# A change to a kernel

A Trainium2 kernel in raw Bass. Each change is traced through the code before it is run; then its result is given, and at the end why.

## The inputs

From the reference program:

~~~python
kernel_name = 'mk_adaln_ffn_d1_seqx_r4_bf0c65'
~~~

The reference program's inputs, by name, type and shape:

~~~text
x: float32 [32, 64, 1024]
cond_128: float32 [32, 128]
fside_S_0: float32 [64]
L0_cond_weight: float32 [64, 16, 9]
L0_cond_c_weight: float32 [64, 128]
L0_ffn_A_w: float32 [512, 1024]
L0_ffn_B_w: float32 [1024, 512]
L0_ffn_Wq_w: float32 [16, 1024]
L0_ffn_keys: float32 [64, 16]
~~~

## The kernel

This version passes the check below. Lines that stand in the diff are not repeated here, as marked.

~~~python
from contextlib import ExitStack
import concourse.bass as bass
from concourse import mybir
ALU = mybir.AluOpType
ACT = mybir.ActivationFunctionType
F32 = mybir.dt.float32
F32R = mybir.dt.float32r
P = 128
# ... lines 9 to 20 stand in the diff
JQ = J + RD
HB = JQ // 2
E = 64
RANK = 8
JC = J // P
D = 128
SMALL_CW, SMALL_C, SMALL_B, SMALL_K = 0, 64, 96, 100
SMALL = 164
def adaln_ffn(nc, x_blocks, x_rows, conv_w, a_wq, b_w, small, out):
    with ExitStack() as ctx:
        def sb(name, shape, dt=F32):
            return ctx.enter_context(nc.sbuf_tensor(name, shape, dt))
        def ps(name, shape):
            return ctx.enter_context(nc.psum_tensor(name, shape, F32))
# ... lines 35 to 49 stand in the diff
        h_lo = sb("h_lo", [P, 2, R, P], F32R)
# ... lines 51 to 57 stand in the diff
        cw = sb("cw", [P, 2 * NG, R, CI])
        u = sb("u", [P, 2 * NG, 32])
        z_g = sb("z_g", [P, 2, J])
        zt_hi = sb("zt_hi", [P, 2, JC, P], F32R)
        zt_lo = sb("zt_lo", [P, 2, JC, P], F32R)
        q_s = sb("q_s", [P, P])
        q_t = sb("q_t", [P, P])
        sc = sb("sc", [P, E])
        sc_a = sb("sc_a", [P, E])
        sc_b = sb("sc_b", [P, E])
        top_a = sb("top_a", [P, 8])
        top_b = sb("top_b", [P, 8])
        neg_max = sb("neg_max", [P, 1])
        e_all = sb("e_all", [P, E])
# ... lines 72 to 82 stand in the diff
        s_ident = sem("s_ident")
        s_w = [sem(f"s_w{k}") for k in range(2)]
        s_x0 = [sem(f"s_x0{g}") for g in range(NG)]
        s_x1 = [sem(f"s_x1{g}") for g in range(NG)]
        s_xb = [sem(f"s_xb{k}") for k in range(XB)]
        s_xn = [sem(f"s_xn{k}") for k in range(XN)]
        s_a = [sem(f"s_a{r}") for r in range(R)]
        s_b = [sem(f"s_b{c}") for c in range(JC)]
        s_small = sem("s_small")
        s_st = [sem(f"s_st{k}") for k in range(XN)]
        s_whi = sem("s_whi")
# ... lines 94 to 100 stand in the diff
        s_hhi = sem("s_hhi")
        s_hlo = sem("s_hlo")
        s_ahi = sem("s_ahi")
        s_alo = sem("s_alo")
        s_bhi = sem("s_bhi")
        s_blo = sem("s_blo")
        s_cw = sem("s_cw")
        s_up = sem("s_up")
        s_u = sem("s_u")
        s_zq = sem("s_zq")
        s_z = sem("s_z")
        s_q = sem("s_q")
        s_qz = sem("s_qz")
        s_ahd = sem("s_ahd")
        s_qtp = sem("s_qtp")
        s_qt = sem("s_qt")
        s_scp = sem("s_scp")
        s_nm = sem("s_nm")
        s_e = sem("s_e")
        s_dve = sem("s_dve")
        s_alone = sem("s_alone")
        s_zg = sem("s_zg")
        s_ztp = sem("s_ztp")
        s_zthi = sem("s_zthi")
        s_ztlo = sem("s_ztlo")
        s_out = sem("s_out")
        s_added = sem("s_added")
        block = ctx.enter_context(nc.Block())
        STEPS = 7
        A_DVE = (5, 7)
# ... lines 131 to 147 stand in the diff
            if t == NT - 1:
                return ((p_out[:, 0, :], 0, 512), (p_out[:, 1, 0:256], 512, 768), (p_z[:, 0, 0:256], 768, 1024))
            return ((p_out[:, 0, :], 0, 512), (p_out[:, 1, :], 512, 1024))
        @block.sync
        def _(sp):
            def load_blocks(t):
# ... lines 154 to 163 stand in the diff
                    sp.wait_ge(s_added, 2 * t + k + 1)
# ... lines 165 to 173 stand in the diff
            load_blocks(3)
            for c in range(JC):
# ... lines 176 to 185 stand in the diff
                    load_rows(i + 1)
            store(NT - 2)
            store(NT - 1)
            for k in range(XN):
                last = NT - XN + k
                sp.wait_ge(s_st[k], 32 * (last // XN) + 16 * len(parts(last)))
        @block.gpsimd
        def _(pool):
            nc.gpsimd.memset(ones[:], 1.0).then_inc(s_ones, 1)
            nc.gpsimd.memset(ident[:], 0.0).then_inc(s_iz, 1)
            nc.gpsimd.memset(q_s[:], 0.0).then_inc(s_qz, 1)
            pool.wait_ge(s_iz, 1)
            nc.gpsimd.affine_select(out=ident[:], in_=ident[:], compare_op=ALU.not_equal, fill=1.0, base=0,
                                    pattern=[[-1, P]], channel_multiplier=1).then_inc(s_ident, 1)
# ... lines 200 to 224 stand in the diff
                    act.wait_ge(s_u, 1)
                if t >= 2:
# ... lines 227 to 235 stand in the diff
                    act.wait_ge(s_z, t - 1)
                high(h_hi[:, t % 2], h_t[:], s_hhi)
            def split_a(r):
                act.wait_ge(s_a[r], 16)
                high(a_hi[:, r, :], a_raw[:, r, :], s_ahi)
            def split_b(c):
                act.wait_ge(s_b[c], 16)
                high(b_hi[:, c, :], b_raw[:, c, :], s_bhi)
            def split_z(t):
                act.wait_ge(s_ztp, t + 1)
                if t >= 2:
                    act.wait_ge(s_out, 2 * (t - 1))
                high(zt_hi[:, t % 2], p_t[:].rearrange("j (c t) -> j c t", c=JC), s_zthi)
            def take_q(i):
                act.wait_ge(s_zq, i + 1)
                if i == 0:
                    act.wait_ge(s_qz, 1)
                if i >= 1:
                    act.wait_ge(s_qtp, i)
# ... lines 255 to 261 stand in the diff
            act.dma_start(sm[:], small).then_inc(s_small, 16)
            split_w(0)
            split_x(0, 0)
            split_x(0, 1)
            split_x(1, 0)
            split_x(1, 1)
            add_u(0, 0)
            add_u(0, 1)
            split_x(2)
            split_h(0)
            for r in A_ACT:
                split_a(r)
            add_u(1, 0)
            add_u(1, 1)
            split_x(3)
            add_u(2, 0)
            add_u(2, 1)
            take_q(0)
            copy_q(0)
            split_h(1)
            add_u(3, 0)
            add_u(3, 1)
            exp(0)
            split_x(4)
            split_b(0)
            split_h(2)
            take_q(1)
            split_b(1)
            copy_q(1)
            split_b(2)
# ... lines 292 to 337 stand in the diff
                        pe.wait_ge(s_hhi, t + 1)
                        if t == 1:
                            pe.wait_ge(s_hc, 2 * NG)
                        if t == 2:
                            pe.wait_ge(s_zg, 2)
                        if t >= 3:
                            pe.wait_ge(s_zg, 2 * t)
                    if k == 1 and 1 in banks:
                        pe.wait_ge(s_hlo, t + 1)
                h, a = ((h_hi, a_hi), (h_lo, a_hi), (h_hi, a_lo))[k]
                for r in chunks:
                    if t == 0 and k == 0:
                        pe.wait_ge(*a_hi_done(r))
                    if t == 0 and k == 2:
                        pe.wait_ge(s_alo, r + 1)
                    for b in banks:
                        mm = nc.tensor.matmul(z_bank(t, b)[:, 0:HB], h[:, t % 2, r, :], a[:, r, b * HB:(b + 1) * HB],
                                              start=k == 0 and r == 0, stop=k == 2 and r == R - 1)
                        if k == 2 and r == R - 1:
                            mm.then_inc(s_zq if b else s_z, 1)
            def turn_q(i):
                pe.wait_ge(s_q, i + 1)
                if i >= 1:
# ... lines 361 to 372 stand in the diff
                    mm = nc.tensor.transpose(p_t[:, c * P:(c + 1) * P], z_g[:, t % 2, c * P:(c + 1) * P], ident[:])
                mm.then_inc(s_ztp, 1)
            def out_part(t, k):
                dst, start, stop = parts(t)[k]
                cols = slice(start, stop)
                if k == 0:
                    pe.wait_ge(s_zthi, t + 1)
                    pe.wait_ge(s_ztlo, t + 1)
                if k < 2 and t >= 1:
                    pe.wait_ge(s_added, 2 * (t - 1) + k + 1)
                if t == 0:
                    pe.wait_ge(s_zg, 4)
                for c in range(JC):
                    if t == 0 and k == 0:
                        pe.wait_ge(s_bhi, c + 1)
                        pe.wait_ge(s_blo, c + 1)
                    nc.tensor.matmul(dst, zt_hi[:, t % 2, c, :], b_hi[:, c, cols], start=c == 0, stop=False)
                    nc.tensor.matmul(dst, zt_hi[:, t % 2, c, :], b_lo[:, c, cols], start=False, stop=False)
                    mm = nc.tensor.matmul(dst, zt_lo[:, t % 2, c, :], b_hi[:, c, cols], start=False, stop=c == JC - 1)
# ... lines 392 to 412 stand in the diff
            z_product(2, 0, (1,), range(R))
            turn_q(1)
# ... lines 415 to 431 stand in the diff
                    z_product(i, k, (1,), range(R))
                z_product(i, 0, (0,), range(R))
                z_product(i, 1, (0,), range(R // 2))
                turn_q(i)
                z_product(i, 1, (0,), range(R // 2, R))
# ... lines 437 to 444 stand in the diff
            turn_z(NT - 1)
            out_part(NT - 2, 0)
            out_part(NT - 2, 1)
            out_part(NT - 1, 0)
            out_part(NT - 1, 1)
            out_part(NT - 1, 2)
        @block.vector
        def _(dve):
            def low(dst, src, hi, s):
# ... lines 454 to 467 stand in the diff
                nc.vector.transpose(h_rows[:, :, :, g, :],
                                    h_c[:, t % 2, g].rearrange("q n (k c) -> q n k c", c=CI)).then_inc(s_tr, 1)
            def split_h(t):
                dve.wait_ge(s_hhi, t + 1)
                low(h_lo[:, t % 2], h_t[:], h_hi[:, t % 2], s_hlo)
            def split_a(r):
                dve.wait_ge(*a_hi_done(r))
                low(a_lo[:, r, :], a_raw[:, r, :], a_hi[:, r, :], s_alo)
            def round_a(r):
                dve.wait_ge(s_a[r], 16)
                nc.vector.tensor_copy(a_hi[:, r, :], a_raw[:, r, :]).then_inc(s_ahd, 1)
            def split_b(c):
                dve.wait_ge(s_bhi, c + 1)
                low(b_lo[:, c, :], b_raw[:, c, :], b_hi[:, c, :], s_blo)
            def split_z(t):
                dve.wait_ge(s_zthi, t + 1)
# ... lines 484 to 490 stand in the diff
                step(i, n)
                dve.sem_inc(s_alone, 1)
            def choose(i):
                step_alone(i, 1)
                nc.vector.max(top_a[:], sc[:]).then_inc(s_dve, 1)
                step(i, 2)
                nc.vector.tensor_scalar(neg_max[:], top_a[:, 0:1], -1.0, None, ALU.mult).then_inc(s_nm, 1)
                nc.vector.match_replace(sc_a[:], top_a[:], sc[:], TAKEN).then_inc(s_dve, 1)
                step_alone(i, 3)
                nc.vector.max(top_b[:], sc_a[:]).then_inc(s_dve, 1)
                step_alone(i, 4)
                nc.vector.match_replace(sc_b[:], top_b[:], sc_a[:], TAKEN).then_inc(s_dve, 1)
            def weigh(i):
                step(i, 5)
                dve.wait_ge(s_e, i + 1)
                nc.vector.scalar_tensor_tensor(out=e_top[:], in0=sc_b[:], scalar=TAKEN, in1=e_all[:],
                                               op0=ALU.is_equal, op1=ALU.mult, accum_out=e_sum[:]).then_inc(s_dve, 1)
                step(i, 6)
                nc.vector.reciprocal(e_inv[:], e_sum[:]).then_inc(s_dve, 1)
            def gate(i):
                step(i, 7)
                if i >= 2:
                    dve.wait_ge(s_ztp, i - 1)
                dve.wait_ge(s_z, i + 1)
                for k, lo, hi in ((1, HB, J), (0, 0, HB)):
                    es = slice(lo // RANK, hi // RANK)
                    nc.vector.scalar_tensor_tensor(
                        out=z_g[:, i % 2, lo:hi].rearrange("t (e k) -> t e k", k=RANK),
                        in0=z_bank(i, k)[:, 0:hi - lo].rearrange("t (e k) -> t e k", k=RANK), scalar=e_inv[:, 0:1],
                        in1=e_top[:, es].unsqueeze(2).to_broadcast([P, es.stop - es.start, RANK]),
                        op0=ALU.mult, op1=ALU.mult).then_inc(s_zg, 1)
            def add(t, k):
                src, lo, hi = parts(t)[k]
                dve.wait_ge(s_out, 2 * t + k + 1)
                if k == 0:
                    dve.wait_ge(s_xn[t % XN], 16 * (t // XN + 1))
                nc.vector.scalar_tensor_tensor(out=x_nat[:, t % XN, lo:hi], in0=src, scalar=SCALING,
                                               in1=x_nat[:, t % XN, lo:hi], op0=ALU.mult, op1=ALU.add).then_inc(s_added, 1)
            split_x(0, 0)
            split_w(0)
            split_x(0, 1)
            dve.wait_ge(s_up, 1)
            nc.vector.tensor_tensor(u[:], p_t[:, 0:P].rearrange("c (g n) -> c g n", g=2 * NG),
                                    sm[:, SMALL_B:SMALL_B + 2 * NG].unsqueeze(2).to_broadcast([P, 2 * NG, 32]),
                                    ALU.add).then_inc(s_u, 1)
            split_x(1, 0)
            split_x(1, 1)
            turn_h(0, 0)
            turn_h(0, 1)
            split_x(2)
            split_h(0)
            split_a(0)
            round_a(5)
            split_a(1)
            round_a(7)
            for r in range(2, R):
                split_a(r)
            split_x(3)
            turn_h(1, 0)
            turn_h(1, 1)
            split_h(1)
            copy_scores(0)
            choose(0)
            turn_h(2, 0)
            turn_h(2, 1)
# ... lines 556 to 591 stand in the diff
            add(NT - 2, 1)
            add(NT - 1, 0)
            add(NT - 1, 1)
            add(NT - 1, 2)
def laid_out(x, cond, bias, conv_w, cond_w, A_w, B_w, Wq_w, keys):
# ... lines 597 to 603 stand in the diff
    for s in range(2):
        for p in range(R):
            for r in range(R):
                k = R * s + p - r
                if 0 <= k <= 8:
# ... lines 609 to 615 stand in the diff
    small[:, SMALL_CW:SMALL_CW + 64] = cond_w.T
    small[:, SMALL_C:SMALL_C + 32] = cond.T
    small[:, SMALL_B:SMALL_B + 2 * NG] = np.tile(bias.reshape(2 * NG, CI).T, (R, 1))
    small[0:RD, SMALL_K:SMALL_K + E] = keys.T
    return {"x_blocks": x_blocks, "x_rows": x_rows, "conv_w": w, "a_wq": a, "b_w": b, "small": small}
_INS = ["x", "cond_128", "fside_S_0", "L0_cond_weight", "L0_cond_c_weight", "L0_ffn_A_w", "L0_ffn_B_w",
        "L0_ffn_Wq_w", "L0_ffn_keys"]
def kernel(**inputs):
    import numpy as np
    import concourse.bacc as bacc
    from concourse.bass_utils import run_bass_kernel_spmd
    nc = bacc.Bacc("TRN2", target_bir_lowering=False, num_devices=1)
    arrays, args = {}, []
    for name, a in laid_out(*(np.asarray(inputs[n]) for n in _INS)).items():
        a = np.ascontiguousarray(a)
        arrays[f"in_{name}"] = a
        args.append(nc.dram_tensor(f"in_{name}", a.shape, mybir.dt.from_np(a.dtype), kind="ExternalInput").ap())
    args.append(nc.dram_tensor("out_dram", (NT, P, L), F32, kind="ExternalOutput").ap())
    adaln_ffn(nc, *args)
    r = run_bass_kernel_spmd(nc, [arrays], core_ids=[0])
    rows = r.results[0]["out_dram"].reshape(2, 8, NN, 32, L)
    return np.ascontiguousarray(rows.transpose(1, 2, 0, 3, 4).reshape(32, 64, L))
~~~

## The check

Each version is built for the chip and then run in the instruction-level simulator with its race detector on. The run must end, and the outputs must be finite and agree with the reference within bounds. A version can fail by a data race, a semaphore race, a deadlock, NaN or inf, wrong values, a read of memory that it has not written, or a refusal by the build. The simulator fills memory that was never written with NaN and refuses most reads of bytes that still belong to an earlier tile.

## Change 1, to the kernel above

~~~diff
--- before.py
+++ after.py
@@ -9,12 +9,14 @@
 TAKEN = -float(2**127)
 SCALING = 2.0
 NT = 16
+TW = 5
 NN = 4
 NG = 2
 CI = 16
 R = 8
 LB = 128
 NM = LB + 1
+LK = LB // 2
 L = 1024
 J = 512
 RD = 16
@@ -35,15 +37,22 @@
         def sem(name):
             return ctx.enter_context(nc.semaphore(name))
         XB, XN = 3, 4
+        XE, XO = NG * NN * (LK + 1), NG * NN * LK
+        XS, XG = XE + XO, NN * NM
         ident = sb("ident", [P, P])
         ones = sb("ones", [P, P])
-        x_blk = sb("x_blk", [P, XB, NG, NN, NM])
-        x_hi = sb("x_hi", [P, 2, NG, NN, NM], F32R)
-        x_lo = sb("x_lo", [P, 2, NG, NN, NM], F32R)
+        x_blk = sb("x_blk", [P, XB, XS + 2 * XO])
+        x_hi = sb("x_hi", [P, 2, 3 * XO], F32R)
+        x_lo = sb("x_lo", [P, 2, 3 * XO], F32R)
         x_nat = sb("x_nat", [P, XN, L])
+        b_raw = x_nat
         w_raw = sb("w_raw", [P, 2, 2, NG, P])
-        w_hi = sb("w_hi", [P, 2, 2, NG, P], F32R)
-        w_lo = sb("w_lo", [P, 2, 2, NG, P], F32R)
+        w_hi = sb("w_hi", [P, 2, NG, P], F32R)
+        w_lo = sb("w_lo", [P, 2, NG, P], F32R)
+        ws_raw = sb("ws_raw", [P, 2, NG, P])
+        ws_hi = sb("ws_hi", [P, NG, P], F32R)
+        ws_lo = sb("ws_lo", [P, NG, P], F32R)
+        conv_s = sb("conv_s", [P, NG, NN, LK])
         h_c = sb("h_c", [P, 2, NG, NN, LB])
         h_t = sb("h_t", [P, R, P])
         h_hi = sb("h_hi", [P, 2, R, P], F32R)
@@ -51,7 +60,6 @@
         a_raw = sb("a_raw", [P, R, JQ])
         a_hi = sb("a_hi", [P, R, JQ], F32R)
         a_lo = sb("a_lo", [P, R, JQ], F32R)
-        b_raw = sb("b_raw", [P, JC, L])
         b_hi = sb("b_hi", [P, JC, L], F32R)
         b_lo = sb("b_lo", [P, JC, L], F32R)
         sm = sb("sm", [P, SMALL])
@@ -72,11 +80,10 @@
         e_top = sb("e_top", [P, E])
         e_sum = sb("e_sum", [P, 1])
         e_inv = sb("e_inv", [P, 1])
-        p_conv = ps("p_conv", [P, NG, 512])
+        p_conv = ps("p_conv", [P, NG + 1, 512])
         p_z = ps("p_z", [P, 2, 512])
         p_out = ps("p_out", [P, 2, 512])
         p_t = ps("p_t", [P, 512])
-        p_q = ps("p_q", [P, 512])
         QT, SC = slice(0, P), slice(P, P + E)
         s_ones = sem("s_ones")
         s_iz = sem("s_iz")
@@ -94,7 +101,13 @@
         s_wlo = sem("s_wlo")
         s_xhi = sem("s_xhi")
         s_xlo = sem("s_xlo")
-        s_xlp = sem("s_xlp")
+        s_xd = sem("s_xd")
+        s_ws = sem("s_ws")
+        s_wshi = sem("s_wshi")
+        s_wslo = sem("s_wslo")
+        s_cs = sem("s_cs")
+        s_cu = sem("s_cu")
+        s_hw = sem("s_hw")
         s_conv = sem("s_conv")
         s_hc = sem("s_hc")
         s_tr = sem("s_tr")
@@ -131,17 +144,23 @@
         A_ACT = tuple(r for r in range(R) if r not in A_DVE)
         def a_hi_done(r):
             return (s_ahd, A_DVE.index(r) + 1) if r in A_DVE else (s_ahi, A_ACT.index(r) + 1)
-        def x_pieces(t):
-            return [slice(g, g + 1) for g in range(NG)] if t < 2 else [slice(0, NG)]
         def x_split_count(t):
             return NG * (t + 1) if t < 2 else t + 3
-        X_POOL = 4
         def x_lo_done(t, g=NG - 1):
-            if t == X_POOL:
-                return s_xlp, 1
-            return s_xlo, x_split_count(t) + (g + 1 - NG if t < 2 else 0) - (t > X_POOL)
-        def conv_bank(t, g):
-            return p_out[:, g, :] if t == 1 else p_conv[:, g, :]
+            return s_xlo, x_split_count(t) + (g + 1 - NG if t < 2 else 0)
+        def x_part(x, t, k):
+            if t < 2:
+                return x[:, k * XG:(k + 1) * XG]
+            return x[:, 0:XS] if t < TW else x[:, 0:3 * XO]
+        def x_raw(t, k):
+            return x_part(x_blk[:, t % XB] if t < TW else x_blk[:, t % XB, XE:], t, k)
+        def rows_done(t, g):
+            return (s_hc, NG * t + g + 1) if t < TW else (s_hw, NG * (t - TW) + g + 1)
+        def conv_rows(t, g):
+            if t == 0 and g == 0:
+                return p_conv[:, 0:2, 0:256]
+            bank = p_conv[:, NG if t == 0 else g, :] if t != 1 else p_out[:, g, :]
+            return bank.rearrange("q (ab nk) -> q ab nk", ab=2)
         def z_bank(t, k):
             return (p_out if t == 1 else p_z)[:, k, :]
         def parts(t):
@@ -154,10 +173,12 @@
                 if t >= XB:
                     sp.wait_ge(s_xhi, x_split_count(t - XB))
                     sp.wait_ge(*x_lo_done(t - XB))
-                sp.dma_start(x_blk[:, t % XB], x_blocks[t]).then_inc(s_xb[t % XB], 16)
+                sp.dma_start(x_blk[:, t % XB, 0:XS], x_blocks[t]).then_inc(s_xb[t % XB], 16)
             def load_rows(t):
                 if t >= XN:
                     sp.wait_ge(s_st[t % XN], 32 * (t // XN))
+                else:
+                    sp.wait_ge(s_blo, t + 1)
                 sp.dma_start(x_nat[:, t % XN, :], x_rows[t]).then_inc(s_xn[t % XN], 16)
             def store(t):
                 for k, (_, lo, hi) in enumerate(parts(t)):
@@ -165,9 +186,9 @@
                     sp.dma_start(out[t][:, lo:hi], x_nat[:, t % XN, lo:hi]).then_inc(s_st[t % XN], 16)
             sp.dma_start(w_raw[:, 0], conv_w[:, 0]).then_inc(s_w[0], 16)
             for g in range(NG):
-                sp.dma_start(x_blk[:, 0, g], x_blocks[0][:, g]).then_inc(s_x0[g], 16)
+                sp.dma_start(x_part(x_blk[:, 0], 0, g), x_part(x_blocks[0], 0, g)).then_inc(s_x0[g], 16)
             for g in range(NG):
-                sp.dma_start(x_blk[:, 1, g], x_blocks[1][:, g]).then_inc(s_x1[g], 16)
+                sp.dma_start(x_part(x_blk[:, 1], 1, g), x_part(x_blocks[1], 1, g)).then_inc(s_x1[g], 16)
             load_blocks(2)
             for r in range(R):
                 sp.dma_start(a_raw[:, r, :], a_wq[:, r]).then_inc(s_a[r], 16)
@@ -176,10 +197,11 @@
                 sp.dma_start(b_raw[:, c, :], b_w[:, c]).then_inc(s_b[c], 16)
             load_blocks(4)
             sp.dma_start(w_raw[:, 1], conv_w[:, 1]).then_inc(s_w[1], 16)
+            load_blocks(5)
             for t in range(XN):
                 load_rows(t)
             for i in range(2, NT):
-                if i + 3 < NT:
+                if 2 < i and i + 3 < NT:
                     load_blocks(i + 3)
                 store(i - 2)
                 if 1 <= i - 2 and i + 1 < NT:
@@ -200,25 +222,29 @@
             pool.wait_ge(s_small, 16)
             nc.gpsimd.tensor_copy(cw[:], sm[:, SMALL_CW:SMALL_CW + 64].rearrange("d (g c) -> d g c", c=CI).unsqueeze(2)
                                   .to_broadcast([P, 2 * NG, R, CI])).then_inc(s_cw, 1)
-            t = X_POOL
-            pool.wait_ge(s_xhi, x_split_count(t))
-            nc.gpsimd.tensor_tensor(x_lo[:, t % 2], x_blk[:, t % XB], x_hi[:, t % 2].bitcast(F32),
-                                    ALU.subtract).then_inc(s_xlp, 1)
         @block.scalar
         def _(act):
             def high(dst, src, s):
                 nc.scalar.activation(dst, src, ACT.Copy).then_inc(s, 1)
             def split_w(pair):
                 act.wait_ge(s_w[pair], 16)
-                high(w_hi[:, pair], w_raw[:, pair], s_whi)
+                if pair == 1:
+                    act.wait_ge(s_conv, NG * 8)
+                high(w_hi[:], w_raw[:, pair], s_whi)
             def split_x(t, k=0):
                 if t >= 2:
                     act.wait_ge(s_conv, NG * (t - 1))
                     act.wait_ge(s_xb[t % XB], 16 * (t // XB + (t % XB == 2)))
                 else:
                     act.wait_ge((s_x0, s_x1)[t][k], 16)
-                at = x_pieces(t)[k]
-                high(x_hi[:, t % 2, at], x_blk[:, t % XB, at], s_xhi)
+                if t >= TW:
+                    act.wait_ge(s_xd, t - TW + 1)
+                high(x_part(x_hi[:, t % 2], t, k), x_raw(t, k), s_xhi)
+            def sum_w(pair):
+                act.wait_ge(s_ws, pair + 1)
+                if pair == 1:
+                    act.wait_ge(s_conv, NG * 8)
+                high(ws_hi[:], ws_raw[:, pair], s_wshi)
             def add_u(t, g):
                 act.wait_ge(s_conv, NG * t + g + 1)
                 if t == 0:
@@ -227,9 +253,20 @@
                     act.wait_ge(s_tr, NG * (t - 2) + g + 1)
                 for n in range(NN):
                     at = t % 8 * NN + n
-                    last = nc.scalar.activation(h_c[:, t % 2, g, n, :], conv_bank(t, g)[:, n * LB:(n + 1) * LB], ACT.Identity,
-                                                bias=u[:, t // 8 * NG + g, at:at + 1])
+                    last = nc.scalar.activation(h_c[:, t % 2, g, n, :].rearrange("q (ab k) -> q ab k", ab=2),
+                                                conv_rows(t, g)[:, :, n * LK:(n + 1) * LK],
+                                                ACT.Identity, bias=u[:, t // 8 * NG + g, at:at + 1])
                 last.then_inc(s_hc, 1)
+            def add_u_shared(t):
+                act.wait_ge(s_cs, t - TW + 1)
+                if t > TW:
+                    act.wait_ge(s_hw, NG * (t - TW))
+                for g in range(NG):
+                    for n in range(NN):
+                        at = t % 8 * NN + n
+                        last = nc.scalar.activation(conv_s[:, g, n, :], p_conv[:, NG, (g * NN + n) * LK:(g * NN + n + 1) * LK],
+                                                    ACT.Identity, bias=u[:, t // 8 * NG + g, at:at + 1])
+                    last.then_inc(s_cu, 1)
             def split_h(t):
                 act.wait_ge(s_tr, NG * (t + 1))
                 if t >= 2:
@@ -255,7 +292,7 @@
                 nc.scalar.activation(q_s[:, 0:RD], z_bank(i, 1)[:, J - HB:HB], ACT.Copy).then_inc(s_q, 1)
             def copy_q(i):
                 act.wait_ge(s_qtp, i + 1)
-                nc.scalar.activation(q_t[:], p_q[:, QT], ACT.Copy).then_inc(s_qt, 1)
+                nc.scalar.activation(q_t[:], p_t[:, QT], ACT.Copy).then_inc(s_qt, 1)
             def exp(i):
                 act.wait_ge(s_nm, i + 1)
                 nc.scalar.activation(e_all[:], sc[:], ACT.Exp, bias=neg_max[:]).then_inc(s_e, 1)
@@ -292,46 +329,108 @@
             split_b(3)
             take_q(2)
             exp(1)
+            copy_q(2)
+            split_h(3)
             split_z(0)
-            copy_q(2)
             for i in range(2, NT):
-                if i == 2:
-                    split_h(3)
-                else:
+                if i > 2:
                     take_q(i)
                     copy_q(i)
                 exp(i)
-                if i + 2 < NT:
+                if i + 2 < TW:
                     add_u(i + 2, 0)
                     add_u(i + 2, 1)
+                elif i + 2 < NT:
+                    add_u_shared(i + 2)
                 split_z(i - 1)
                 if i + 2 < NT:
                     split_h(i + 2)
-                if i == 4:
+                if i == 2:
+                    sum_w(0)
+                if i == 5:
                     split_w(1)
+                    sum_w(1)
                 if i + 3 < NT:
                     split_x(i + 3)
             split_z(NT - 1)
         @block.tensor
         def _(pe):
-            def conv(t, g):
+            def direct(t, g, ab, k, first, last):
+                w, x = ((w_hi, x_hi), (w_hi, x_lo), (w_lo, x_hi))[k]
+                blocks = x[:, t % 2, g * XG:(g + 1) * XG]
+                even = blocks[:, 0:NN * (LK + 1)].rearrange("p (n k) -> p n k", n=NN)
+                odd = blocks[:, NN * (LK + 1):].rearrange("p (n k) -> p n k", n=NN)
+                for s, half in enumerate((odd, even[:, :, 1:LK + 1]) if ab else (even[:, :, 0:LK], odd)):
+                    mm = nc.tensor.matmul(conv_rows(t, g)[:, ab, :], w[:, s, g, :], half,
+                                          start=first and s == 0, stop=last and s == 1)
+                return mm
+            def conv_direct(t, g):
+                pe.wait_ge(s_xhi, x_split_count(t) + (g - 1 if t < 2 else 0))
+                if t >= 3:
+                    pe.wait_ge(*rows_done(t - 1, g))
+                for ab in range(2):
+                    direct(t, g, ab, 0, True, False)
+                    direct(t, g, ab, 2, False, False)
+                    pe.wait_ge(*x_lo_done(t, g))
+                    mm = direct(t, g, ab, 1, False, True)
+                mm.then_inc(s_conv, 1)
+            def conv_first():
+                pe.wait_ge(s_whi, 1)
+                pe.wait_ge(s_xhi, 1)
+                for ab in range(2):
+                    direct(0, 0, ab, 0, True, False)
+                pe.wait_ge(s_xlo, 1)
+                for ab in range(2):
+                    direct(0, 0, ab, 1, False, False)
+                pe.wait_ge(s_wlo, 1)
+                for ab in range(2):
+                    mm = direct(0, 0, ab, 2, False, True)
+                mm.then_inc(s_conv, 1)
+                conv_direct(0, 1)
+            def conv_third():
+                pe.wait_ge(s_xhi, x_split_count(2))
+                pe.wait_ge(*rows_done(0, 0))
+                for ab in range(2):
+                    for k, last in ((0, False), (2, False), (1, True)):
+                        if k == 1:
+                            pe.wait_ge(*x_lo_done(2))
+                        for g in range(NG):
+                            mm = direct(2, g, ab, k, k == 0, last)
+                            if last and ab == 1:
+                                mm.then_inc(s_conv, 1)
+            def conv_products(t, g, dst, ws, part):
+                for k, (w, x) in enumerate(((ws[0], x_hi), (ws[1], x_hi), (ws[0], x_lo))):
+                    if x is x_lo:
+                        pe.wait_ge(*x_lo_done(t))
+                    at = (part * NG + g) * 256
+                    mm = nc.tensor.matmul(dst, w, x[:, t % 2, at:at + 256], start=k == 0, stop=k == 2)
+                return mm
+            def conv_shared(t):
                 pair = t // 8
-                bank = conv_bank(t, g)
-                if t % 8 == 0 and g == 0:
+                if t == TW or t == 8:
+                    pe.wait_ge(s_wshi, pair + 1)
+                    pe.wait_ge(s_wslo, pair + 1)
                     pe.wait_ge(s_whi, pair + 1)
-                pe.wait_ge(s_xhi, x_split_count(t) + (g - 1 if t < 2 else 0))
-                if t >= 2:
-                    pe.wait_ge(s_hc, NG * (t - 2 if t == 2 else t - 1) + g + 1)
-                for k, (w, x) in enumerate(((w_hi, x_hi), (w_hi, x_lo), (w_lo, x_hi)) if t < 3 else
-                                           ((w_hi, x_hi), (w_lo, x_hi), (w_hi, x_lo))):
-                    if x is x_lo:
-                        pe.wait_ge(*x_lo_done(t, g))
-                    if w is w_lo and t % 8 == 0 and g == 0:
-                        pe.wait_ge(s_wlo, pair + 1)
-                    for s in range(2):
-                        mm = nc.tensor.matmul(bank, w[:, pair, s, g, :], x[:, t % 2, g, :, s:s + LB],
-                                              start=k == 0 and s == 0, stop=k == 2 and s == 1)
-                mm.then_inc(s_conv, 1)
+                    pe.wait_ge(s_wlo, pair + 1)
+                pe.wait_ge(s_xhi, x_split_count(t))
+                if t > TW:
+                    pe.wait_ge(s_cu, NG * (t - TW))
+                for g in range(NG):
+                    mm = conv_products(t, g, p_conv[:, NG, g * 256:(g + 1) * 256],
+                                       (ws_hi[:, g, :], ws_lo[:, g, :]), 0)
+                mm.then_inc(s_cs, 1)
+                for g in range(NG):
+                    pe.wait_ge(*rows_done(t - 1, g))
+                    for ab in range(2):
+                        mm = conv_products(t, g, p_conv[:, g, ab * 256:(ab + 1) * 256],
+                                           (w_hi[:, ab, g, :], w_lo[:, ab, g, :]), 1 + ab)
+                    mm.then_inc(s_conv, 1)
+            def conv(t):
+                if t >= TW:
+                    conv_shared(t)
+                else:
+                    for g in range(NG):
+                        conv_direct(t, g)
             def z_product(t, k, banks, chunks):
                 if chunks[0] == 0:
                     if k == 0 and 1 in banks:
@@ -361,12 +460,16 @@
                     pe.wait_ge(s_dve, STEPS * (i - 1) + 1)
                 else:
                     pe.wait_ge(s_ident, 1)
-                nc.tensor.transpose(p_q[:, QT], q_s[:], ident[:]).then_inc(s_qtp, 1)
+                    pe.wait_ge(s_u, 1)
+                if i >= 3:
+                    pe.wait_ge(s_ztlo, i - 1)
+                nc.tensor.transpose(p_t[:, QT], q_s[:], ident[:]).then_inc(s_qtp, 1)
             def scores(i):
                 pe.wait_ge(s_qt, i + 1)
-                nc.tensor.matmul(p_q[:, SC], q_t[:], sm[:, SMALL_K:SMALL_K + E], start=True, stop=True).then_inc(s_scp, 1)
+                nc.tensor.matmul(p_t[:, SC], q_t[:], sm[:, SMALL_K:SMALL_K + E], start=True, stop=True).then_inc(s_scp, 1)
             def turn_z(t):
                 pe.wait_ge(s_zg, 2 * (t + 1))
+                pe.wait_ge(s_dve, STEPS * (min(t + 1, NT - 1) if t else 2) + 1)
                 if t >= 1:
                     pe.wait_ge(s_ztlo, t)
                 for c in range(JC):
@@ -392,21 +495,21 @@
                 mm.then_inc(s_out, 1)
             pe.wait_ge(s_ones, 1)
             for _ in range(8):
-                nc.tensor.matmul(p_q[:, 0:P], ones[:], ones[:], start=True, stop=True)
+                nc.tensor.matmul(p_t[:, 0:P], ones[:], ones[:], start=True, stop=True)
             pe.wait_ge(s_cw, 1)
             for g in range(2 * NG):
                 mm = nc.tensor.matmul(p_t[:, g * 32:(g + 1) * 32],
                                       cw[:, g].rearrange("d r c -> d (r c)"),
                                       sm[:, SMALL_C:SMALL_C + 32], start=True, stop=True)
             mm.then_inc(s_up, 1)
-            for t in range(3):
-                for g in range(NG):
-                    conv(t, g)
+            conv_first()
+            conv(1)
+            conv_third()
             for k in range(3):
                 z_product(0, k, (1, 0), range(R))
-            conv(3, 0)
+            conv_direct(3, 0)
             turn_q(0)
-            conv(3, 1)
+            conv_direct(3, 1)
             scores(0)
             for k in range(3):
                 z_product(1, k, (1, 0), range(R))
@@ -415,17 +518,17 @@
             z_product(2, 1, (1,), range(R))
             scores(1)
             z_product(2, 2, (1,), range(R))
-            turn_z(0)
             z_product(2, 0, (0,), range(R))
             z_product(2, 1, (0,), range(R // 2))
             turn_q(2)
             z_product(2, 1, (0,), range(R // 2, R))
             z_product(2, 2, (0,), range(R))
             scores(2)
-            for g in range(NG):
-                conv(4, g)
+            conv_direct(4, 0)
+            turn_z(0)
+            conv_direct(4, 1)
+            out_part(0, 0)
             turn_z(1)
-            out_part(0, 0)
             out_part(0, 1)
             for i in range(3, NT):
                 for k in range(3):
@@ -437,8 +540,7 @@
                 z_product(i, 2, (0,), range(R))
                 scores(i)
                 if i + 2 < NT:
-                    for g in range(NG):
-                        conv(i + 2, g)
+                    conv(i + 2)
                 turn_z(i - 1)
                 out_part(i - 2, 0)
                 out_part(i - 2, 1)
@@ -454,14 +556,35 @@
                 nc.vector.tensor_tensor(dst, src, hi.bitcast(F32), ALU.subtract).then_inc(s, 1)
             def split_w(pair):
                 dve.wait_ge(s_whi, pair + 1)
-                low(w_lo[:, pair], w_raw[:, pair], w_hi[:, pair], s_wlo)
+                low(w_lo[:], w_raw[:, pair], w_hi[:], s_wlo)
             def split_x(t, k=0):
                 dve.wait_ge(s_xhi, x_split_count(t) + (k - 1 if t < 2 else 0))
-                at = x_pieces(t)[k]
-                low(x_lo[:, t % 2, at], x_blk[:, t % XB, at], x_hi[:, t % 2, at], s_xlo)
+                low(x_part(x_lo[:, t % 2], t, k), x_raw(t, k), x_part(x_hi[:, t % 2], t, k), s_xlo)
+            def sum_w(pair):
+                nc.vector.tensor_tensor(ws_raw[:, pair], w_raw[:, pair, 0], w_raw[:, pair, 1], ALU.add).then_inc(s_ws, 1)
+            def split_ws(pair):
+                dve.wait_ge(s_wshi, pair + 1)
+                low(ws_lo[:], ws_raw[:, pair], ws_hi[:], s_wslo)
+            def differ(t):
+                dve.wait_ge(s_xb[t % XB], 16 * (t // XB + (t % XB == 2)))
+                blocks = x_blk[:, t % XB]
+                even = blocks[:, 0:XE].rearrange("p (n k) -> p n k", k=LK + 1)
+                odd = blocks[:, XE:XS].rearrange("p (n k) -> p n k", k=LK)
+                for ab in range(2):
+                    last = nc.vector.tensor_tensor(blocks[:, XS + ab * XO:XS + (ab + 1) * XO].rearrange("p (n k) -> p n k", k=LK),
+                                                   even[:, :, ab:ab + LK], odd, ALU.subtract)
+                last.then_inc(s_xd, 1)
+            def add_shared(t, g):
+                dve.wait_ge(s_conv, NG * t + g + 1)
+                dve.wait_ge(s_cu, NG * (t - TW) + g + 1)
+                dve.wait_ge(s_tr, NG * (t - 2) + g + 1)
+                nc.vector.tensor_tensor(h_c[:, t % 2, g].rearrange("q n (ab k) -> q ab n k", ab=2),
+                                        p_conv[:, g].rearrange("q (ab n k) -> q ab n k", ab=2, n=NN),
+                                        conv_s[:, g].unsqueeze(1).to_broadcast([P, 2, NN, LK]),
+                                        ALU.add).then_inc(s_hw, 1)
             def turn_h(t, g):
                 h_rows = h_t[:].rearrange("l k (n g c) -> l n k g c", n=NN, g=NG)
-                dve.wait_ge(s_hc, NG * t + g + 1)
+                dve.wait_ge(*rows_done(t, g))
                 if t >= 1 and g == 0:
                     dve.wait_ge(s_hhi, t)
                     dve.wait_ge(s_hlo, t)
@@ -484,7 +607,7 @@
                 low(zt_lo[:, t % 2], p_t[:].rearrange("j (c t) -> j c t", c=JC), zt_hi[:, t % 2], s_ztlo)
             def copy_scores(i):
                 dve.wait_ge(s_scp, i + 1)
-                nc.vector.tensor_copy(sc[:], p_q[:, SC]).then_inc(s_dve, 1)
+                nc.vector.tensor_copy(sc[:], p_t[:, SC]).then_inc(s_dve, 1)
             def step(i, n):
                 dve.wait_ge(s_dve, STEPS * i + n)
             def step_alone(i, n):
@@ -556,36 +679,50 @@
             weigh(0)
             gate(0)
             split_h(2)
+            split_x(4)
             split_b(0)
             copy_scores(1)
             choose(1)
             weigh(1)
             gate(1)
-            split_z(0)
             split_b(1)
             turn_h(3, 0)
             turn_h(3, 1)
             split_b(2)
             split_b(3)
+            copy_scores(2)
+            split_z(0)
             for i in range(2, NT):
-                copy_scores(i)
+                if i > 2:
+                    copy_scores(i)
                 choose(i)
                 if i == 2:
                     split_h(3)
+                if TW <= i + 3 < NT:
+                    if i == 2:
+                        sum_w(0)
+                    differ(i + 3)
                 weigh(i)
-                if i + 2 < NT:
-                    turn_h(i + 2, 0)
                 gate(i)
-                if i + 2 < NT:
-                    turn_h(i + 2, 1)
+                for g in range(NG):
+                    if i + 2 < NT:
+                        if i + 2 >= TW:
+                            add_shared(i + 2, g)
+                        turn_h(i + 2, g)
                 split_z(i - 1)
                 if i + 2 < NT:
                     split_h(i + 2)
+                if i == 2:
+                    split_ws(0)
+                if i + 3 < NT:
+                    split_x(i + 3)
                 add(i - 2, 0)
                 if i == 4:
+                    dve.wait_ge(s_w[1], 16)
+                    sum_w(1)
+                if i == 5:
                     split_w(1)
-                if i + 3 < NT:
-                    split_x(i + 3)
+                    split_ws(1)
                 add(i - 2, 1)
             split_z(NT - 1)
             add(NT - 2, 0)
@@ -597,7 +734,11 @@
     import numpy as np
     padded = np.zeros((32, 64, R * NM), np.float32)
     padded[:, :, 4:4 + L] = x
-    x_blocks = padded.reshape(8, NN, 2, NG, CI, NM, R).transpose(2, 0, 4, 6, 3, 1, 5).reshape(NT, P, NG, NN, NM)
+    blocks = padded.reshape(8, NN, 2, NG, CI, NM, R).transpose(2, 0, 4, 6, 3, 1, 5).reshape(NT, P, NG, NN, NM)
+    even, odd = blocks[..., 0::2], blocks[..., 1::2]
+    by_group = np.concatenate([even.reshape(NT, P, NG, -1), odd.reshape(NT, P, NG, -1)], axis=3).reshape(NT, P, -1)
+    by_kind = np.concatenate([even.reshape(NT, P, -1), odd.reshape(NT, P, -1)], axis=2)
+    x_blocks = np.concatenate([by_group[:TW], by_kind[TW:]], axis=0)
     x_rows = x.reshape(8, NN, 2, 32, L).transpose(2, 0, 1, 3, 4).reshape(NT, P, L)
     w = np.zeros((CI, R, 2, 2, NG, 4, 2, CI), np.float32)
     taps = conv_w.reshape(2, NG, CI, CI, 9)
@@ -609,7 +750,7 @@
                     w[:, p, :, s, :, r % 4, r // 4, :] = taps[..., k].transpose(3, 0, 1, 2)
     w = w.reshape(P, 2, 2, NG, P)
     def chunked(m):
-        return m.reshape(-1, 4, 32, 2, 4).transpose(4, 2, 1, 3, 0).reshape(P, R, -1)
+        return m.reshape(-1, 2, 32, 2, 2, 4).transpose(5, 2, 3, 1, 4, 0).reshape(P, R, -1)
     a = np.concatenate([chunked(A_w), chunked(Wq_w)], axis=2)
     b = B_w.T.reshape(JC, P, L).transpose(1, 0, 2)
     small = np.zeros((P, SMALL), np.float32)
~~~

### Trace

1. The diff in order.
   - Constants: `TW=5`, `LK=64`.
   - SBUF: `x_blk`, `x_hi` and `x_lo` flattened and enlarged; `b_raw = x_nat`; `w_hi`/`w_lo` lose the pair dimension; `ws_raw`, `ws_hi`, `ws_lo`, `conv_s` new.
   - PSUM: `p_conv` has 3 banks, `p_q` is removed, and `p_t` takes its uses.
   - Semaphores: `s_xlp` leaves; `s_xd, s_ws, s_wshi, s_wslo, s_cs, s_cu, s_hw` arrive.
   - SP: `load_rows` waits on `s_blo`; `load_blocks(5)` is hoisted.
   - Pool: the `x_lo` work for t=4 is removed.
   - ACT: `sum_w`, `add_u_shared`, reordered `split_z(0)`.
   - PE: `direct`, `conv_first`, `conv_third`, `conv_shared`, new waits in `turn_q` and `turn_z`.
   - DVE: `differ`, `add_shared`, `sum_w`, `split_ws`, reordering.
   - Host: even/odd block layout, `chunked` permuted.

2. Space. XE=520, XO=512, XS=1032. In bytes per partition:
   - `ident`+`ones` 1024, `x_blk` 24672, `x_hi`+`x_lo` 24576, `x_nat` 16384, `w_raw` 4096, `w_hi`+`w_lo` 4096: 74848.
   - `ws_*` 4096, `conv_s` 2048, `h_c` 8192, `h_t` 4096, `h_hi`+`h_lo` 16384: 109664.
   - Three `a` buffers 50688, two `b` 32768, `sm` 656: 193776.
   - `cw` 2048, `u` 512, `z_g` 4096, `zt` 8192, `q` 1024, small ones about 1360: about 211000.

   The Trainium skill's SBUF page gives about 208 KiB (212992) usable, so about 2 KB remain. PSUM is 3+2+2+1 = 8 banks, exactly full.

3. Algebra. Block m gives w0·x[m]+w1·x[m+1]. In `direct`, ab=0 pairs even[k], odd[k]; ab=1 pairs odd[k], even[k+1]: right. Shared: (w0+w1)·odd + w0·(even[k]-odd[k]) gives ab=0, and (w0+w1)·odd + w1·(even[k+1]-odd[k]) gives ab=1. `differ` subtracts `odd` from `even[:, :, ab:ab+LK]`, and the weight is `w_hi[:, ab, g, :]`. `x_raw` from XE holds odd, diff0, diff1, 512 each; `at=(part*NG+g)*256` picks them. The layouts agree.

4. Does the host's A permutation match h? Stored row m' = ab*64+k with m=2k+ab, k=khi*32+klo. `reshape(-1, 2, 32, 2, 2, 4)` splits l into khi, klo, ab, c, d; transpose (5,2,3,1,4,0) gives partition d*32+klo and chunk (ab,khi,c). The old form gave partition d*32+b and chunk (a,c), with a=m//32. It is the same rule with m' for m, so it holds.

5. Accumulation bits: `start` clears a whole bank's bits on the quadrants its output touches. `conv_first` interleaves ab, but `conv_rows(0,0)` is `p_conv[:, 0:2, 0:256]`, one bank per ab. `conv_direct` finishes ab=0 (k 0,2,1) before ab=1 starts in that bank. `conv_third` interleaves g, in banks 0 and 1, and finishes ab=0 first. In `conv_shared` each 256-column group ends before the next start. No open group loses its bits.

6. Bank reuse. t=0 uses banks 0,1 then 2; t=1 uses `p_out`; t=2 waits `s_hc>=1`, which covers ACT's read of both banks 0 and 1. t=3 waits 5 and 6. t=5 waits 9 and 10 for banks 0 and 1; bank 2 was read by `add_u(0,1)`, long passed. t=6 waits `s_cu>=2` and `s_hw>=1,2`; t=15 waits `s_cu>=20`. `add_shared` reads bank g after `s_conv` 2t+g+1, while PE may write only the other bank.

7. `p_t` in place of `p_q`. `turn_q(0)` waits `s_u`, so DVE's read of the condition product is over. `scores(i)` waits `s_qt` i+1. `turn_q(i)` waits `s_dve>=7(i-1)+1`, the preceding `copy_scores`. `turn_z(0)` waits 7*2+1=15, after `copy_scores(2)`; `turn_z(1)` waits 15 and `s_ztlo>=1`; `turn_q(3)` waits `s_ztlo>=2`; `turn_z(15)` waits 106, the last `copy_scores`. DVE's `split_z` follows `s_zthi`, so ACT and DVE do not read together. Each writer of the bank is fenced from its readers.

8. Can the moved `split_z(0)` deadlock? DVE performs `copy_scores(2)`, then waits on ACT's `split_z(0)`. ACT first needs `exp(1)` (choose(1) done), `copy_q(2)`, and `split_h(3)` with `s_tr` 8 from `turn_h(3)`, earlier on DVE. PE reaches `turn_z(0)` after `conv_direct(4,0)`, which needs `s_hc` 7, `s_xhi` 7, `s_xlo` 7; DVE's `split_x(4)` stands before `split_b(0)`. Nothing waits on later work.

9. x buffers. With the Pool path gone, `s_xlo` counts 1,2,3,4,5,... in program order, so t=4 is 7 and t=5 is 8, matching `x_split_count`. `differ(5)` waits `s_xb[2]>=32`; loads 2 and 5 give 32. It writes columns from XS, which the DMA never touches; the old contents were read before DVE saw `s_xhi(t-3)`. ACT waits `s_xd`; DVE's `split_x` waits `s_xhi`, ordering its own earlier write. `x_hi` reuse waits `s_conv>=2(t-1)`.

10. SP progress. `load_blocks(5)` waits counts 5 from t=2. `load_rows(0..3)` wait `s_blo` 1..4, after both readers of that `b_raw` chunk, since DVE first waited `s_bhi`. `load_blocks(6)` at i=3 follows `store(0)`, which needs DVE's i=2 adds; `differ(6)` is in DVE i=3. Generally load i+3 precedes store i-2, so `differ` has no circular wait.

11. Weights. `sum_w(0)` on DVE is ordered with the DMA through its earlier wait on `s_whi`. `split_w(1)` and `sum_w(1)` on ACT wait `s_conv>=16`, after tile 7's products, which follow its shared products on PE's in-order queue. Rewrites of `w_lo` and `ws_lo` wait `s_whi` 2 and `s_wshi` 2. Tile 8's convolution at i=6 waits for all four at 2. `s_ws` 2 comes from DVE i=4, ahead of ACT i=5: no cycle.

12. h rows. `add_shared` waits `s_tr` 2(t-2)+g+1 before overwriting the `h_c` slot; `turn_h` waits `s_hw`, covering the same-engine read. `conv_s` is rewritten after `s_hw>=2(t-TW)`. Operands: one PSUM input and one SBUF input on DVE, which is legal.

13. Weighing. `step_alone`'s use is unchanged. The riskiest new access is `turn_z` overwriting the scores in `p_t`, closed by `pe.wait_ge(s_dve, STEPS * (min(t + 1, NT - 1) if t else 2) + 1)`. The space margin is narrow but positive. The forecast is that the version passes.

Verdict before the run: it passes the check (chance of passing: 88 in 100).

### Result

The version passed the check.

## Why change 1 passed

A near version deadlocked:

~~~text
DeadlockException: Deadlock detected!
simulate(): machine quiescent with 13 timeline(s) still parked — deadlock:
  Core 0: ACT waits for PE, PE waits for ACT.
  Core 0: ACT is stuck at I-336 (Activation, kernel.py:228): s_ztp (Sem169) is 0 and must be >= 1. PE I-1030 (Matmult, kernel.py:477) would add 1, but comes 18 instructions after I-1008, where PE is stuck; 15 more instructions would add to it.
  Core 0: PE is stuck at I-1008 (Matmult, kernel.py:470): s_qt (Sem162) is 2 and must be >= 3. ACT I-338 (Activation, kernel.py:295) would add 1, but comes 1 instruction after I-336, where ACT is stuck; 13 more instructions would add to it.
[cut]
~~~

From that version to this one:

~~~diff
--- before.py
+++ after.py
@@ -330,10 +330,9 @@
             take_q(2)
             exp(1)
+            copy_q(2)
+            split_h(3)
             split_z(0)
-            copy_q(2)
             for i in range(2, NT):
-                if i == 2:
-                    split_h(3)
-                else:
+                if i > 2:
                     take_q(i)
                     copy_q(i)
~~~

The new ACT order was the likeliest place to break. `p_t` now holds the scores, and `turn_z(0)` moved behind `scores(2)` on PE and waits for `s_dve` 7*2+1 = 15, the increment of `copy_scores(2)`. PE's `scores(2)` waits for `s_qt` 3, which `copy_q(2)` gives, while ACT's `split_z(0)` waits for `s_ztp` 1, which `turn_z(0)` gives. `copy_q(2)` must therefore precede `split_z(0)` on ACT, and this version places it there.

The near version has them the other way round. Its message names that cycle: ACT I-336 is parked with `s_ztp` at 0, one instruction before I-338, which would raise `s_qt`. PE I-1008 is parked with `s_qt` at 2, before I-1030, which would raise `s_ztp`.

The kernel before the change also had `split_z(0)` before `copy_q(2)`. There PE ran `turn_z(0)` before `scores(2)`, with no `s_dve` wait, so no cycle formed.

Moving `split_h(3)` ahead as well does not look necessary: nothing PE needs up to `turn_z(0)` waits for it (not run). The deciding rule comes from the code and the message: a wait holds everything behind it on an in-order queue.

On a chip. No chip run of this version is shown, and a pass in the simulator leaves that open.

The trace in hindsight. Step 8 decided it, listing `copy_q(2)` ahead of `split_z(0)`. It left out the edge that matters: `scores(2)` waits for `s_qt` 3, before `turn_z(0)`.

Step 8, "(choose(1) done)": `exp(1)` waits for `s_nm` 2, raised midway through `choose(1)`.

Step 6, "PE may write only the other bank": PE can also be writing `p_t` and `p_out` then, since `turn_z` and `out_part` follow `conv`; the conclusion stands, these being separate banks.

Step 9, "the old contents were read before DVE saw `s_xhi(t-3)`": that covers ACT's read alone. DVE's own `split_x(t-3)` reads those columns after that wait; `differ(t)` is still behind it, since load t waits for that `s_xlo` count and `differ(t)` waits for load t.

The pass settles the narrow SBUF total and, for the simulator, the absence of a circular wait.

To carry over. When two results come to share one PSUM bank and a PE transpose moves behind another product, check that each in-order consumer queue serves them in PE's new order, not the old one.
